# A change to a kernel

A Trainium2 kernel in raw Bass. Each change is traced through the code before it is run; then its result is given, and at the end why.

## The inputs

From the reference program:

~~~python
kernel_name = 'mk_adaln_ffn_d2_seqx_r4_e2e80c'
~~~

The reference program's inputs, by name, type and shape:

~~~text
x: float32 [32, 64, 1024]
cond_512: float32 [32, 128]
L0_cond_weights: float32 [4, 64, 64, 3]
L0_cond_biases: float32 [4, 64]
L0_cond_mod_w: float32 [4, 64, 128]
L0_cond_mod_b: float32 [4, 64]
L0_ffn_A: float32 [64, 16, 1024]
L0_ffn_B: float32 [64, 1024, 16]
L0_ffn_Wr: float32 [64, 1024]
L1_cond_weights: float32 [4, 64, 64, 3]
L1_cond_biases: float32 [4, 64]
L1_cond_mod_w: float32 [4, 64, 128]
L1_cond_mod_b: float32 [4, 64]
L1_ffn_qweight: int32 [128, 1024]
L1_ffn_scales: float32 [1024, 1]
L1_ffn_zeros: float32 [1024, 1]
L1_ffn_bias: float32 [1024]
~~~

## The kernel

This version passes the check below. Parts that the changes do not touch are left out, as marked.

~~~python
from contextlib import ExitStack
import numpy as np
import concourse.bass as bass
import concourse.mybir as mybir
F32 = mybir.dt.float32
F32R = mybir.dt.float32r
I32 = mybir.dt.int32
ALU = mybir.AluOpType
ACT = mybir.ActivationFunctionType
AX = mybir.AxisListType
class Buffers:
    pass
B, C, D = 32, 64, 1024
# ... lines 14 to 21 left out
KT = D // P
# ... lines 23 to 31 left out
def program(nc, t):
    with ExitStack() as outer:
        def sem(name):
            return outer.enter_context(nc.semaphore(name))
        def tensor(stack, name, shape, dt):
            return stack.enter_context(nc.sbuf_tensor(name, shape, dt))
        conv_ps = [outer.enter_context(nc.psum_tensor(f"conv_ps{i}", [P, 512], F32)) for i in range(2)]
        fold_ps = [outer.enter_context(nc.psum_tensor(f"fold_ps{i}", [P, 512], F32)) for i in range(2)]
        prod_ps = [outer.enter_context(nc.psum_tensor(f"prod_ps{i}", [P, 512], F32)) for i in range(2)]
# ... lines 41 to 54 left out
        S = Buffers()
        S.link = sem("link")
        S.edges_clear = sem("edges_clear")
        S.edges_loaded = sem("edges_loaded")
        S.edges_copied = sem("edges_copied")
        S.ident_ready = sem("ident_ready")
        S.eps_ready = sem("eps_ready")
        S.pool_link = sem("pool_link")
        S.style_loaded, S.taps_loaded, S.cols_loaded = sem("style_loaded"), sem("taps_loaded"), sem("cols_loaded")
        S.w1_loaded, S.f3_loaded, S.w2_loaded = sem("w1_loaded"), sem("f3_loaded"), sem("w2_loaded")
        S.down_loaded, S.up_loaded, S.turn_loaded = sem("down_loaded"), sem("up_loaded"), sem("turn_loaded")
        S.down_blurred, S.up_blurred, S.turn_blurred = sem("down_blurred"), sem("up_blurred"), sem("turn_blurred")
        S.hi = {g: sem(f"hi_{g}") for g in ("w1", "f3", "f2", "turn", "w2", "down")}
        S.lo = {g: sem(f"lo_{g}") for g in ("w1", "f3", "f2", "turn", "w2", "down")}
        S.down_ready = sem("down_ready")
        S.scale3_ready = sem("scale3_ready")
        S.a_hi_ready, S.a_lo_ready = sem("a_hi_ready"), sem("a_lo_ready")
        S.style_done = sem("style_done")
        S.style_sq_ready = sem("style_sq_ready")
        S.style_tab_ready = sem("style_tab_ready")
        S.pads_ready = sem("pads_ready")
        S.tiles_cleared = sem("tiles_cleared")
        S.three_ready = sem("three_ready")
        S.head_blurred = {g: sem(f"head_blurred_{g}") for g in ("down", "f2", "turn")}
        S.squares_done = sem("squares_done")
        S.tables_ready = sem("tables_ready")
        S.inner_done = sem("inner_done")
        S.inner_ready = sem("inner_ready")
        S.root_ready = sem("root_ready")
        S.bias4_ready = sem("bias4_ready")
        S.edge_ready = sem("edge_ready")
        S.edge_done = sem("edge_done")
        S.edges_done = sem("edges_done")
        S.fold3_done = sem("fold3_done")
        S.fold_in_hi = sem("fold_in_hi")
        S.fold_in_ready = sem("fold_in_ready")
        S.fold3_ready = sem("fold3_ready")
        S.fold2_done = sem("fold2_done")
        S.fold3_hi = sem("fold3_hi")
        S.fold2_ready = sem("fold2_ready")
        S.fold2_lo = sem("fold2_lo")
        S.sums_reduced = sem("sums_reduced")
        S.cond_done = sem("cond_done")
        S.cond_out = sem("cond_out")
        S.fold2_hi = sem("fold2_hi")
        S.xin_loaded0 = sem("xin_loaded0")
        S.xin_loaded1 = sem("xin_loaded1")
        S.layer1_done = sem("layer1_done")
        S.xin_hi = sem("xin_hi")
        S.xin_split = sem("xin_split")
        S.cond_ready = sem("cond_ready")
        S.layer1_scaled = sem("layer1_scaled")
        S.layer1_hi = sem("layer1_hi")
        S.layer1_ready = sem("layer1_ready")
        S.turned = sem("turned")
        S.xt_hi = sem("xt_hi")
        S.xt_ready = sem("xt_ready")
        S.x1_ready = sem("x1_ready")
        S.hidden_done = sem("hidden_done")
        S.gated = sem("gated")
        S.gated_turned = sem("gated_turned")
        S.hgt_ready = sem("hgt_ready")
        S.out_done = sem("out_done")
        S.top_max = sem("top_max")
        S.exp_ready = sem("exp_ready")
        S.hgt_hi = sem("hgt_hi")
        S.tail = sem("tail")
        S.res_loaded = sem("res_loaded")
        S.slot_loaded = [sem(f"slot_loaded{k}") for k in range(SLOTS)]
        S.rowsum_done = sem("rowsum_done")
        S.rowsum_read = sem("rowsum_read")
        S.biased = sem("biased")
        S.y_ready = sem("y_ready")
        S.x1_stored = sem("x1_stored")
        S.quant_loaded = sem("quant_loaded")
        S.consts_loaded = sem("consts_loaded")
        S.ident_clear = sem("ident_clear")
        S.spread_ready = sem("spread_ready")
        S.y_stored = sem("y_stored")
        S.last_stored = sem("last_stored")
        S.quant_ready = sem("quant_ready")
        S.nibble_ready = sem("nibble_ready")
        S.b_hi_ready = sem("b_hi_ready")
        S.b_lo_ready = sem("b_lo_ready")
        S.a_loaded = [sem(f"a_loaded{k}") for k in range(KT)]
        S.b_loaded = [sem(f"b_loaded{k}") for k in range(KT)]
# ... lines 141 to 148 left out
        def products(out, stationary, hi, lo, moving_hi, moving_lo):
            n = len(stationary)
            for i, w in enumerate(stationary):
                nc.tensor.matmul(out, hi(w), moving_hi(i), start=(i == 0), stop=False)
                nc.tensor.matmul(out, hi(w), moving_lo(i), start=False, stop=False)
                last = nc.tensor.matmul(out, lo(w), moving_hi(i), start=False, stop=(i == n - 1))
# ... lines 155 to 167 left out
        def setup_kept(stack, L, s):
# ... lines 169 to 172 left out
            s.down = T("down", [P, 5, C])
# ... lines 174 to 187 left out
        def setup_edges(stack, L, s):
            T = lambda n, s, d=F32: tensor(stack, f"L{L}_{n}", s, d)
            s.w2_raw, s.turn = T("w2_raw", [P, 2 * P]), T("turn", [P, 8, C])
# ... lines 191 to 228 left out
        tables_ps = (turn_ps[0], fold_ps[0])
        inner_ps = (turn_ps[1], fold_ps[0])
        def style_tensor(pe, L, s):
            pe.wait_ge(S.style_loaded, 16 * (L + 1))
            for l in range(LAYERS):
                last = nc.tensor.matmul(tables_ps[L][:, 64 + l * B:64 + (l + 1) * B], s.mod_wT[:, l, :], s.style_T, start=True, stop=True)
            last.then_inc(S.style_done, 1)
        def squares_tensor(pe, L, s):
            pe.wait_ge(S.style_sq_ready, L + 1)
            for l in range(LAYERS):
                last = nc.tensor.matmul(tables_ps[L][:, 256 + l * B:256 + (l + 1) * B], s.wsum_T[:, l].rearrange("i two o -> i (two o)"),
                                        s.style_sq[0:C, l, :], start=True, stop=True)
            last.then_inc(S.squares_done, 1)
        def inner_tensor(pe, L, s, step):
            pe.wait_ge(S.inner_ready, 2 * L + step + 1)
            nc.tensor.matmul(inner_ps[L][:, step * B:(step + 1) * B], s.wsum_T[:, LAYERS + step].rearrange("i two o -> i (two o)"),
                             (s.bias2, s.inner)[step][0:C, :], start=True, stop=True).then_inc(S.inner_done, 1)
        TURN_TILES = ((4, 7), (0, 3), (6, 5), (2, 1))
        flat2 = lambda w: w[:, :, :].rearrange("p q m -> p (q m)")
        def tile_group(s, group):
            return {"w1": (flat2(w1_hi), flat2(w1_lo), s.w1_raw[:, :]),
                    "f3": (flat2(fold3_hi), flat2(fold3_lo), s.f3_raw[:, :]),
                    "w2": (flat2(s.w2_hi), flat2(s.w2_lo), s.w2_raw[:, :]),
                    "f2": (fold2_hi[:, :], fold2_lo[:, :], flat2(s.up)),
                    "turn": (flat2(s.turn_hi), flat2(s.turn_lo), flat2(s.turn)),
                    "down": (s.down_hi[:, :], s.down_lo[:, :], flat2(s.down))}[group]
        def tile_hi(L, s, group):
            hi, _, raw = tile_group(s, group)
            scale = SCALE if group in ("w1", "f3", "w2") else 1.0
            nc.scalar.activation(hi, raw, ACT.Identity, scale=scale).then_inc(S.hi[group], 1)
        def raw_lo(v, L, s, group):
            hi, lo, raw = tile_group(s, group)
            v.wait_ge(S.hi[group], L + 1)
            nc.vector.scalar_tensor_tensor(out=lo, in0=raw, scalar=SCALE, in1=hi.bitcast(F32), op0=ALU.mult, op1=ALU.subtract).then_inc(S.lo[group], 1)
        def blurred_lo(pool, L, s, group):
            hi, lo, blurred = tile_group(s, group)
            pool.wait_ge(S.hi[group], L + 1)
            nc.gpsimd.tensor_tensor(lo, blurred, hi.bitcast(F32), ALU.subtract).then_inc(S.lo[group], 1)
        def act_down(act, L, s):
            act.wait_ge(S.down_blurred, L)
            nc.scalar.activation(down_T[:, :, :], s.down[:, 1:4, :], ACT.Identity).then_inc(S.down_ready, 1)
        def act_root(act, L, s):
            act.wait_ge(S.squares_done, L + 1)
            if L == 0:
# ... lines 273 to 279 stand in the diff
                pe.wait_ge(S.ident_ready, 1)
                pe.wait_ge(S.three_ready, 1)
                steps = [(s.three, s.down_raw[:, 0:2, :], 0), (s.three, s.down_raw[:, 2:4, :], 1), (ident, s.down_raw[:, 1:2, :], 0),
                         (ident, s.down_raw[:, 0:1, :], 1), (ident, s.down_raw[:, 3:4, :], 1), (ident, s.down_raw[:, 2:3, :], 2)]
            elif group == "f2":
                pe.wait_ge(S.up_loaded, 16)
# ... lines 286 to 291 stand in the diff
                n = blocks.shape[1]
                last = nc.tensor.matmul(head_ps[group][:, first * C:(first + n) * C], w[:, :], blocks.rearrange("p q c -> p (q c)"),
                                        start=(i == 0), stop=(i == len(steps) - 1), skip_group_check=True)
            last.then_inc(S.head_blurred[group], 1)
        def head_tile(s, group):
            return {"f2": (fold2_hi[:, C:5 * C], fold2_lo[:, C:5 * C], head_ps["f2"][:, 0:4 * C], SCALE / 4),
                    "turn": (flat2(s.turn_hi), flat2(s.turn_lo), flat2(s.turn), 1.0),
                    "down": (s.down_hi[:, C:4 * C], s.down_lo[:, C:4 * C], flat2(down_T), 1.0)}[group]
        def head_hi(act, s, group):
            hi, _, whole, scale = head_tile(s, group)
            if group == "down":
                act.wait_ge(S.down_ready, 1)
            elif group == "turn":
                act.wait_ge(S.turn_blurred, 1)
            else:
                act.wait_ge(S.head_blurred[group], 1)
            nc.scalar.activation(hi, whole, ACT.Identity, scale=scale).then_inc(S.hi[group], 1)
        def head_turn(act, s):
            act.wait_ge(S.head_blurred["turn"], 1)
            blocks = head_ps["turn"][:, :].rearrange("p (h j c) -> p h j c", h=2, j=4)
            for n, two in enumerate((slice(0, 4, 3), slice(2, 0, -1))):
                last = nc.scalar.activation(s.turn[:, 4 * n:4 * n + 4, :].rearrange("p (h j) c -> p h j c", h=2), blocks[:, ::-1, two, :],
                                            ACT.Identity, scale=SCALE / 4)
            last.then_inc(S.turn_blurred, 1)
        def head_lo(v, s, group):
            v.wait_ge(S.hi[group], 1)
            v.wait_ge(S.tiles_cleared, 1)
            hi, lo, whole, scale = head_tile(s, group)
            if scale == 1.0:
                last = low(lo, whole, hi)
            else:
                last = nc.vector.scalar_tensor_tensor(out=lo, in0=whole, scalar=scale, in1=hi.bitcast(F32), op0=ALU.mult, op1=ALU.subtract)
            last.then_inc(S.lo[group], 1)
        def head_down(act, s):
            act.wait_ge(S.head_blurred["down"], 1)
            nc.scalar.activation(flat2(down_T), head_ps["down"][:, 0:DOWN_PAIRS * C], ACT.Identity, scale=SCALE / 8).then_inc(S.down_ready, 1)
        pool_links = [0]
        def pool_link(pool, ins):
            pool_links[0] += 1
            ins.then_inc(S.pool_link, 1)
            pool.wait_ge(S.pool_link, pool_links[0])
        def fold_pads(pool, s):
            G = nc.gpsimd
            G.memset(s.down[:, 0:5:4, :], 0.0)
# ... lines 336 to 340 left out
        def blur_down(pool, L, s):
# ... lines 342 to 345 left out
            G.tensor_tensor(s.down[:, 1:4:2, :], s.down_three[:, 0:4:3, :], s.down_raw[:, 1:3, :], ALU.add)
            pool_link(pool, G.tensor_tensor(s.down_sum[:, :, :], s.down_three[:, 1:3, :], s.down_raw[:, 0:4:3, :], ALU.add))
            G.tensor_tensor(s.down[:, 2, :], s.down_sum[:, 0, :], s.down_sum[:, 1, :], ALU.add).then_inc(S.down_blurred, 1)
# ... lines 349 to 356 left out
        def blur_turn(pool, L, s):
# ... lines 358 to 364 left out
            for tile, (first, second) in enumerate(TURN_TILES):
                two = slice(first, second + 1, second - first) if second > first else slice(first, second - 1 if second else None, second - first)
                last = G.tensor_tensor(s.turn[:, 2 * tile:2 * tile + 2, :], s.turn_in[:, two, :], s.turn_out[:, two, :], ALU.add)
# ... lines 368 to 377 left out
        def tap_sums_vector(v, s):
            V = nc.vector
            link(v, V.tensor_reduce(s.wsum_T[:, LAYERS:, 0, :], s.taps[:, 2:4, :, :], AX.X, ALU.add))
            V.tensor_copy(s.wsum_T[:, LAYERS:, 1, :], s.wsum_T[:, LAYERS:, 0, :])
# ... lines 382 to 390 left out
        def tables_vector(v, L, s):
            n = L + 1
            V = nc.vector
            if not L:
                raw_lo(v, 0, s, "f3")
# ... lines 396 to 409 left out
            if L:
                bias_vector(v, L, s)
        def bias_vector(v, L, s):
            V = nc.vector
            st = lambda l: style_tab[:, l, :]
            bi = lambda l: bias_of(s, l)
            V.tensor_scalar(s.bias2[:, :], st(2), bi(1), 2.0, ALU.mult, ALU.mult).then_inc(S.inner_ready, 1)
            V.tensor_scalar(s.edge2[:, :], st(2), bi(1), -0.25, ALU.mult, ALU.mult)
            link(v, V.tensor_scalar(s.bias3[:, :], st(3), bi(2), None, ALU.mult))
# ... lines 419 to 427 left out
        def edge_tensor(pe, L, s, layer):
            flat = lambda ap: ap.rearrange("p s j b -> p s (j b)")
            part = lambda w, k, j: (lambda i: flat(w[k][:, :, i:i + j, :]))
            sides = lambda ps, j: ps[:, 0:2 * j * B].rearrange("p (s j) -> p s j", s=2)
            pe.wait_ge(S.edge_ready, 4 * L + layer + 1)
            pe.wait_ge(S.lo[("w1", "turn", "w2", "down")[layer]], L + 1)
            if layer == 0:
                last = products(sides(prod_ps[0], 3), (0, 1), tiles(w1_hi), tiles(w1_lo), part(s.edge_hi, 0, 3), part(s.edge_lo, 0, 3))
            elif layer == 1:
                for m in range(2):
                    last = products(sides(prod_ps[m], 2), (2 * m, 2 * m + 1), tiles(s.turn_hi), tiles(s.turn_lo), part(s.edge_hi, 1, 2), part(s.edge_lo, 1, 2))
            elif layer == 2:
                last = products(sides(prod_ps[0], 3), (0, 1), tiles(s.w2_hi), tiles(s.w2_lo), part(s.edge_hi, 2, 3), part(s.edge_lo, 2, 3))
            else:
                for side in range(2):
                    one = lambda w: (lambda i: w[3][:, side, i, :])
                    last = products(prod_ps[1][:, side * B:(side + 1) * B], (2 + side, 1 + side, side), windows(s.down_hi), windows(s.down_lo), one(s.edge_hi), one(s.edge_lo))
            last.then_inc(S.edge_done, 1)
        def edge_vector(v, L, s, step):
# ... lines 447 to 465 left out
            if step == 1:
                v.wait_ge(S.edge_done, 4 * L + 1)
                link(v, V.tensor_tensor(s.scaled[:, :, :, :].rearrange("p s j b -> p (s j) b"), prod_ps[0][:, 0:6 * B].rearrange("p (j b) -> p j b", b=B),
# ... lines 469 to 474 left out
            if step == 2:
                v.wait_ge(S.edge_done, 4 * L + 2)
                link(v, V.memset(s.edge[2][:, :, :, :], 0.0))
                for m in range(2):
                    four = s.scaled[:, :, 0:2, :]
                    for side in range(2):
                        last = V.tensor_tensor(four[:, side, :, :], prod_ps[m][:, side * 2 * B:(side + 1) * 2 * B].rearrange("p (j b) -> p j b", b=B), wide(scale2, 2), ALU.mult)
# ... lines 482 to 491 left out
            if step == 3:
                v.wait_ge(S.edge_done, 4 * L + 3)
                six = lambda ap: ap[:, :, :, :].rearrange("p s j b -> p (s j) b")
                link(v, V.tensor_tensor(six(s.scaled), prod_ps[0][:, 0:6 * B].rearrange("p (j b) -> p j b", b=B), wide(scale3, 6), ALU.mult))
                link(v, V.tensor_tensor(six(s.edge[3]), six(s.scaled), wide(s.bias3, 6), ALU.add))
                parts(3)
            if step == 4:
                v.wait_ge(S.edge_done, 4 * L + 4)
                link(v, V.tensor_tensor(cond_edge[:, :, :], prod_ps[1][:, 0:2 * B].rearrange("p (s b) -> p s b", s=2), wide(demod_tab[:, 3, :], 2), ALU.mult))
                V.tensor_scalar(cond_edge[:, :, :], cond_edge[:, :, :], bias_of(s, 3), None, ALU.add).then_inc(S.edges_done, 1)
# ... lines 502 to 530 left out
        def dve_fold_start(v, c, bufs):
            for a in range(2):
                v.wait_ge(S.fold_in_hi, 2 * c + a + 1)
                nc.vector.scalar_tensor_tensor(out=bufs.v_lo[:, :, a, :], in0=down_T[:, :, :], scalar=at(scale3, c, a, bufs),
                                               in1=bufs.v_hi[:, :, a, :].bitcast(F32), op0=ALU.mult, op1=ALU.subtract).then_inc(S.fold_in_ready, 1)
        def pe_fold3(pe, c, bufs, first=False):
            pe.wait_ge(S.fold_in_ready, 2 * c + 2)
            if first:
                pe.wait_ge(S.lo["f3"], bufs.first_sample // B + 1)
# ... lines 540 to 542 left out
            hi, lo = flat(bufs.v_hi), flat(bufs.v_lo)
            for n, first_block in enumerate((1, 0)):
                out = fold_ps[0][:, first_block * P:(first_block + DOWN_PAIRS) * P]
                for i, (w, v) in enumerate(((fold3_hi, hi), (fold3_hi, lo), (fold3_lo, hi))):
                    last = nc.tensor.matmul(out, w[:, n, :], v, start=(n == 0 and i == 0), stop=(n == 1 and i == 2), skip_group_check=True)
            last.then_inc(S.fold3_done, 1)
        def fold3_out(a):
            return fold_ps[0][:, :].rearrange("p (m a i) -> p m a i", m=R_PAIRS, a=2)[:, :, a, :]
        def act_fold3(act, c, bufs, first=False):
# ... lines 552 to 554 left out
            if first and bufs.first_sample:
                act.wait_ge(S.lo["f2"], 2)
# ... lines 557 to 565 left out
        def pe_fold2(pe, c, bufs, first=False):
            pe.wait_ge(S.fold3_ready, 2 * c + 2)
            if first:
                pe.wait_ge(S.lo["f2"], bufs.first_sample // B + 1)
            if not first or bufs.first_sample:
                pe.wait_ge(S.fold2_hi, 2 * c)
                pe.wait_ge(S.fold2_ready, c)
            for n, (tile, m, block) in enumerate(FOLD2):
                out = fold_ps[1][:, block * P:(block + 2) * P]
                for i, (w, r) in enumerate(((fold2_hi, bufs.r_hi), (fold2_hi, bufs.r_lo), (fold2_lo, bufs.r_hi))):
                    last = nc.tensor.matmul(out, windows(w)(tile), r[:, m:R_PAIRS:2, :, :], start=(n == 0 and i == 0),
                                            stop=(n == len(FOLD2) - 1 and i == 2), skip_group_check=True)
            last.then_inc(S.fold2_done, 1)
        def act_fold2(act, c, bufs, first=False):
            act.wait_ge(S.fold2_done, c + 1)
            if not first or bufs.first_sample:
                act.wait_ge(S.cond_done, 2 * c)
            flat = lambda ap: ap.rearrange("p q a m -> p (q a) m")
            blocks = fold_ps[1][:, :].rearrange("p (q o) -> p q o", o=C)
            hi = bufs.e_hi
            nc.scalar.activation(flat(hi[:, :, :, 0:C]), blocks, ACT.Identity).then_inc(S.fold2_hi, 1)
            act.wait_ge(S.fold2_hi, 2 * c + 1)
            nc.scalar.activation(flat(hi[0:C, :, :, C:P]), flat(hi[C:P, :, :, 0:C]).bitcast(F32), ACT.Identity)
            nc.scalar.activation(flat(hi[C:P, 0:E_PAIRS - 1, :, C:P]), flat(hi[0:C, 1:E_PAIRS, :, 0:C]).bitcast(F32), ACT.Identity).then_inc(S.fold2_hi, 1)
        def dve_fold2(v, c, bufs):
            flat = lambda ap: ap.rearrange("p q a m -> p (q a) m")
            blocks = fold_ps[1][:, :].rearrange("p (q o) -> p q o", o=C)
            v.wait_ge(S.fold2_hi, 2 * c + 1)
            lo = bufs.e_lo
            low(flat(lo[:, :, :, 0:C]), blocks, flat(bufs.e_hi[:, :, :, 0:C])).then_inc(S.fold2_lo, 1)
            v.wait_ge(S.fold2_lo, c + 1)
            nc.vector.tensor_copy(flat(lo[0:C, :, :, C:P]), flat(lo[C:P, :, :, 0:C]).bitcast(F32))
            nc.vector.tensor_copy(flat(lo[C:P, 0:E_PAIRS - 1, :, C:P]), flat(lo[0:C, 1:E_PAIRS, :, 0:C]).bitcast(F32)).then_inc(S.fold2_ready, 1)
# ... lines 599 to 615 left out
        def pe_layer1(pe, c, a, bufs, first=False):
            pe.wait_ge(S.xin_split, 2 * c + a + 1)
            if first:
                pe.wait_ge(S.lo["w1"], bufs.first_sample // B + 1)
# ... lines 620 to 631 left out
        def dve_layer1(v, c, a, bufs):
            v.wait_ge(S.layer1_hi, 2 * c + a + 1)
            low(bufs.h_lo[a][0:C, 1:H + 1], conv_ps[a][0:C, :], bufs.h_hi[a][0:C, 1:H + 1])
            low(bufs.h_lo[a][C:P, 2:H + 2], conv_ps[a][C:P, :], bufs.h_hi[a][C:P, 2:H + 2]).then_inc(S.layer1_ready, 1)
        def pe_cond(pe, c, a, bufs):
            if a == 0:
                pe.wait_ge(S.fold2_hi, 2 * c + 2)
                pe.wait_ge(S.fold2_ready, c + 1)
            pe.wait_ge(S.layer1_ready, 2 * c + a + 1)
            cut = lambda w: (lambda q: w[a][:, q:q + H])
            products(conv_ps[a][:, :], (3, 2, 1, 0), tiles(bufs.e_hi[:, :, a, :]), tiles(bufs.e_lo[:, :, a, :]), cut(bufs.h_hi), cut(bufs.h_lo)).then_inc(S.cond_done, 1)
        def act_cond(act, c, a, bufs):
            act.wait_ge(S.cond_done, 2 * c + a + 1)
            act.nop(nofuse=True)
            nc.scalar.activation(bufs.cond[:, a, 1:H - 1], conv_ps[a][:, 1:H - 1], ACT.Identity, bias=at(bias4, c, a, bufs),
                                 scale=at(demod_tab[:, LAYERS - 1, :], c, a, bufs)).then_inc(S.cond_out, 1)
        def act_ends(act, c, a, bufs):
            n = 2 * c + a - bufs.first_sample
            ends = cond_edge[:, :, n:n + 1] if isinstance(n, int) else cond_edge[:, :, bass.ds(n, 1)]
            nc.scalar.activation(bufs.cond[:, a, 0:H:H - 1], ends.rearrange("p s u -> p (s u)"), ACT.Identity).then_inc(S.cond_ready, 1)
# ... lines 652 to 660 left out
        def pe_turn(pe, f, bufs, packed):
            for a in range(2):
                pe.wait_ge(S.cond_ready, 2 * f + a + 1)
                for j in range(4):
                    cols = slice(j, H, 4) if packed else slice(j * P, (j + 1) * P)
                    last = nc.tensor.transpose(turn_ps[a][:, j * P:(j + 1) * P], bufs.cond[:, a, cols], ident[:, :])
                last.then_inc(S.turned, 1)
        def act_turn(act, f, bufs):
            for a in range(2):
                act.wait_ge(S.turned, 2 * f + a + 1)
                nc.scalar.activation(bufs.xt_hi[:, :, a * C:(a + 1) * C], turn_ps[a][:, :].rearrange("p (k o) -> p k o", k=KT),
                                     ACT.Identity).then_inc(S.xt_hi, 1)
        def dve_turn(v, f, bufs):
            for a in range(2):
                v.wait_ge(S.xt_hi, 2 * f + a + 1)
                low(bufs.xt_lo[:, :, a * C:(a + 1) * C], turn_ps[a][:, :].rearrange("p (k o) -> p k o", k=KT),
                    bufs.xt_hi[:, :, a * C:(a + 1) * C]).then_inc(S.xt_ready, 1)
        hidden_ps = (prod_ps[0], prod_ps[1], turn_ps[1])
        def pe_hidden_hi(pe, f, n, bufs):
# ... lines 680 to 684 left out
            for k in range(KT):
# ... lines 686 to 689 left out
        def pe_hidden_lo(pe, f, n, bufs):
            cols = slice(*GROUPS[n])
            out = hidden_ps[n][:, 0:cols.stop - cols.start]
            for k in range(KT):
                if n == 0:
                    pe.wait_ge(S.a_lo_ready, k + 1)
                last = nc.tensor.matmul(out, bufs.xt_hi[:, k, :], bufs.a_lo[:, k, cols], start=False, stop=(k == KT - 1))
            last.then_inc(S.hidden_done, 1)
        def pe_hidden(pe, f, n, bufs):
# ... lines 699 to 703 left out
            for k in range(KT):
                nc.tensor.matmul(out, bufs.xt_hi[:, k, :], bufs.a_hi[:, k, cols], start=(k == 0), stop=False)
                nc.tensor.matmul(out, bufs.xt_hi[:, k, :], bufs.a_lo[:, k, cols], start=False, stop=False)
                last = nc.tensor.matmul(out, bufs.xt_lo[:, k, :], bufs.a_hi[:, k, cols], start=False, stop=(k == KT - 1))
# ... lines 708 to 714 left out
        def pe_adapter_out(pe, f, bufs, n, first=False):
            pe.wait_ge(S.hgt_ready, 2 * f + 2)
            cols = slice(n * 512, (n + 1) * 512)
            for k in range(KT):
                if first and n == 0:
                    pe.wait_ge(S.b_lo_ready, k + 1)
                nc.tensor.matmul(prod_ps[n][:, :], bufs.xt_hi[:, k, :], bufs.b_hi[:, k, cols], start=(k == 0), stop=False)
                nc.tensor.matmul(prod_ps[n][:, :], bufs.xt_hi[:, k, :], bufs.b_lo[:, k, cols], start=False, stop=False)
                last = nc.tensor.matmul(prod_ps[n][:, :], bufs.xt_lo[:, k, :], bufs.b_hi[:, k, cols], start=False, stop=(k == KT - 1))
# ... lines 724 to 766 left out
        def dve_first_residual(v, f, bufs):
            v.wait_ge(S.res_loaded, 16 * (f + 1))
            for n in range(2):
                cols = slice(n * 512, (n + 1) * 512)
                v.wait_ge(S.out_done, 2 * f + n + 1)
                nc.vector.scalar_tensor_tensor(out=bufs.res[:, cols], in0=prod_ps[n][:, :], scalar=bufs.norm[:, 2:3], in1=bufs.res[:, cols],
# ... lines 773 to 782 left out
        def pe_quant(pe, f, n, bufs, apart=False):
# ... lines 784 to 788 left out
            for k in range(KT):
                nc.tensor.matmul(prod_ps[n][:, :], bufs.xt_hi[:, k, :], bufs.quant[:, k, cols], start=(k == 0), stop=False)
                last = nc.tensor.matmul(prod_ps[n][:, :], bufs.xt_lo[:, k, :], bufs.quant[:, k, cols], start=False, stop=(k == KT - 1))
# ... lines 792 to 795 left out
        def dve_second_residual(v, f, bufs, last=False):
# ... lines 797 to 803 left out
            for n, cols in enumerate(halves):
                v.wait_ge(S.out_done, 2 * f + n + 1)
                nc.vector.tensor_tensor(bufs.scaled[:, cols], prod_ps[n][:, :], bufs.scales[:, cols], ALU.mult).then_inc(S.x1_ready, 1)
# ... lines 807 to 812 left out
        set0, set1 = Buffers(), Buffers()
# ... lines 814 to 816 left out
        buf0 = level_buffers(conv, 0)
        T0 = lambda n, s, d=F32: tensor(level0, n, s, d)
        buf0.a_hi = T0("a_hi", [P, KT, NE + KR], F32R)
        with ExitStack() as stage:
            a_raw = tensor(stage, "a_raw", [P, KT, NE + KR], F32)
        buf0.a_lo = T0("a_lo", [P, KT, NE + KR], F32R)
        buf0.scores, buf0.rest, buf0.rest2 = T0("scores", [P, NE]), T0("rest", [P, NE]), T0("rest2", [P, NE])
        buf0.chosen = buf0.rest
        buf0.gate_exp, buf0.gate, buf0.top = T0("gate_exp", [P, NE]), T0("gate", [P, NE]), T0("top", [P, 2 * 8])
        buf0.neg_max, buf0.norm = T0("neg_max", [P, 1]), T0("norm", [P, 3])
        buf0.cond = T0("cond0", [P, 2, H])
# ... lines 828 to 831 left out
        buf0.b_hi = T0("b_hi", [P, KT, D], F32R)
# ... lines 833 to 837 left out
        with ExitStack() as stage:
            b_raw = tensor(stage, "b_raw", [P, KT, D], F32)
        buf0.b_lo = T0("b_lo", [P, KT, D], F32R)
        buf0.xt, buf0.res = T0("xt0", [P, KT, 2, P], F32R), T0("res0", [P, D])
        buf0.xt_hi, buf0.xt_lo = buf0.xt[:, :, 0, :], buf0.xt[:, :, 1, :]
        setup_inputs(level0, 1, set1)
        setup_kept(level0, 1, set1)
        buf0.gated = buf0.cond[:, :, :].rearrange("p a h -> p (a h)")
# ... lines 846 to 856 left out
        quant = T1("quant", [P, KT, D], F32R)
# ... lines 858 to 860 left out
        for n, b in enumerate(buf1):
# ... lines 862 to 864 left out
            b.xt_hi, b.xt_lo = T1(f"xt_hi1{n}", [P, KT, P], F32R), T1(f"xt_lo1{n}", [P, KT, P], F32R)
# ... lines 866 to 870 left out
        def act_a(act, first, end):
            act_chunks(act, first, end, S.a_loaded, a_raw, buf0.a_hi, S.a_hi_ready)
        def act_b(act, first, end):
            act_chunks(act, first, end, S.b_loaded, b_raw, buf0.b_hi, S.b_hi_ready)
        def dve_a(v, first, end):
            for k in range(first, end):
                v.wait_ge(S.a_hi_ready, k + 1)
                low(buf0.a_lo[:, k, :], a_raw[:, k, :], buf0.a_hi[:, k, :]).then_inc(S.a_lo_ready, 1)
# ... lines 879 to 900 left out
        def _(sp):
# ... lines 902 to 909 left out
            for k in range(KT):
# ... lines 911 to 916 left out
            for group in ("w1", "f3", "f2", "turn", "w2", "down"):
                sp.wait_ge(S.lo[group], 1)
            for k in range(KT):
# ... lines 920 to 955 left out
        def _(pool):
# ... lines 957 to 985 left out
            blurred_lo(pool, 1, set1, "f2")
# ... lines 987 to 990 left out
            blur_turn(pool, 1, set1)
            for group in ("turn", "down"):
                blurred_lo(pool, 1, set1, group)
            pool.wait_ge(S.x1_ready, 2 * NPAIR + 1)
            pool.dma_start(x_scratch[NPAIR - 1], buf0.res[:, :]).then_inc(S.x1_stored, 16)
            pool.wait_ge(S.x1_stored, 16 * NPAIR)
            pool.wait_ge(S.edges_copied, 1)
            def load_residual(f, slot):
                pool.dma_start(buf1[slot].res[:, :], x_scratch[f - NPAIR]).then_inc(S.slot_loaded[slot], 16)
            def add_bias(slot, loads):
                b = buf1[slot]
                pool.wait_ge(S.slot_loaded[slot], 16 * loads)
                nc.gpsimd.tensor_tensor(b.res[:, :], b.res[:, :], b.bias[:, :], ALU.add).then_inc(S.biased, 1)
            def store_output(f, slot):
                pool.wait_ge(S.y_ready, f - NPAIR + 1)
                pool.dma_start(out_pairs[f - NPAIR], buf1[slot].res[:, :]).then_inc(S.y_stored, 16)
            for f in range(FIRST, FIRST + SLOTS):
                load_residual(f, f % SLOTS)
            pool.wait_ge(S.consts_loaded, 16 * 3)
            pool.wait_ge(S.edges_done, 2)
            add_bias(FIRST % SLOTS, 1)
            with pool.Fori(0, (END - FIRST - 1 - AHEAD) // SLOTS) as n:
                for j in range(SLOTS):
                    f = SLOTS * n + (FIRST + j)
                    slot = (FIRST + j) % SLOTS
                    add_bias((slot + 1) % SLOTS, n + (1 if j + 1 < SLOTS else 2))
                    store_output(f, slot)
                    pool.wait_ge(S.y_stored, 16 * (f - NPAIR) + 16)
                    load_residual(f + SLOTS, slot)
            for f in range(END - 1 - AHEAD, END - 1):
                add_bias((f + 1) % SLOTS, (f + 1 - FIRST) // SLOTS + 1)
                store_output(f, f % SLOTS)
                if f + SLOTS < END:
                    pool.wait_ge(S.y_stored, 16 * (f - NPAIR) + 16)
                    load_residual(f + SLOTS, f % SLOTS)
            pool.wait_ge(S.y_stored, 16 * (NPAIR - 1))
        @block.tensor
        def _(pe):
            style_tensor(pe, 0, set0)
            head_blur(pe, set0, "down")
            squares_tensor(pe, 0, set0)
            pe_layer1(pe, 0, 0, buf0, True)
# ... lines 1033 to 1045 stand in the diff
            pe.wait_ge(S.ident_ready, 1)
            pe.wait_ge(S.spread_ready, 2)
            def first_step(i, first, conv=buf0):
                c = i + 1
                second = conv is not buf0
                pe_layer1(pe, c, 0, conv, second)
# ... lines 1052 to 1059 stand in the diff
                    for n in range(3):
                        pe_hidden_lo(pe, i, n, buf0)
                else:
                    pe_turn(pe, i, buf0, False)
                    pe_layer1(pe, c, 1, conv)
                    pe_fold3(pe, c, conv, second)
                    pe_hidden(pe, i, 0, buf0)
                    pe_fold2(pe, c, conv, second)
            def first_products(i, first=False, conv=buf0):
                c = i + 1
                pe_cond(pe, c, 0, conv)
                pe_gated_turn(pe, i, buf0)
                pe_cond(pe, c, 1, conv)
            def first_pair(i, first):
                first_step(i, first)
                if not first:
                    for n in (1, 2):
                        pe_hidden(pe, i, n, buf0)
                first_products(i)
                for n in range(2):
                    pe_adapter_out(pe, i, buf0, n, first)
            first_pair(0, True)
            with pe.Fori(1, NPAIR - 2) as i:
                first_pair(i, False)
            f = NPAIR - 2
            first_step(f, False)
            style_tensor(pe, 1, set1)
            for n in (1, 2):
                pe_hidden(pe, f, n, buf0)
            first_products(f)
            squares_tensor(pe, 1, set1)
            for n in range(2):
                pe_adapter_out(pe, f, buf0, n)
            slot = lambda f: buf1[f % SLOTS]
            f, c = NPAIR - 1, NPAIR
            first_step(f, False, slot(c))
            inner_tensor(pe, 1, set1, 0)
            for n in (1, 2):
                pe_hidden(pe, f, n, buf0)
            inner_tensor(pe, 1, set1, 1)
            first_products(f, conv=slot(c))
            pe.wait_ge(S.bias4_ready, 2)
            pe_fold3(pe, c + 1, slot(c + 1))
            pe_adapter_out(pe, f, buf0, 0)
            pe_fold2(pe, c + 1, slot(c + 1))
# ... lines 1105 to 1109 left out
            pe_cond(pe, c, 0, slot(c))
            pe_cond(pe, c, 1, slot(c))
            pe.wait_ge(S.x1_ready, 2 * NPAIR + 1)
            edge_tensor(pe, 1, set1, 0)
            c = NPAIR + 2
            pe_fold2(pe, c, slot(c))
            pe_layer1(pe, c, 0, slot(c))
            edge_tensor(pe, 1, set1, 1)
            pe_layer1(pe, c, 1, slot(c))
            pe_fold3(pe, c + 1, slot(c + 1))
            for a in range(2):
                pe_cond(pe, c, a, slot(c))
            i, c = NPAIR, NPAIR + AHEAD
            pe_fold2(pe, c, slot(c))
            pe_layer1(pe, c, 0, slot(c))
            edge_tensor(pe, 1, set1, 2)
            pe_layer1(pe, c, 1, slot(c))
            edge_tensor(pe, 1, set1, 3)
            pe_cond(pe, c, 0, slot(c))
            pe_turn(pe, i, slot(i), True)
            pe_cond(pe, c, 1, slot(c))
            pe.wait_ge(S.quant_ready, KT)
# ... lines 1132 to 1134 left out
            def second_step(i, bufs, after=None):
# ... lines 1136 to 1138 left out
                pe_turn(pe, i, bufs, True)
# ... lines 1140 to 1142 left out
                pe_fold2(pe, c, bufs)
                pe_quant(pe, i, 1, bufs)
                pe_rowsum(pe, i, bufs, turn_ps[0])
                pe_cond(pe, c, 0, bufs)
                if after:
                    pe.wait_ge(S.rowsum_read, i - NPAIR + 2)
                    pe_turn(pe, i + 1, after, True)
                pe_cond(pe, c, 1, bufs)
# ... lines 1151 to 1156 left out
                second_step(f, slot(f), slot(f + 1) if j == SLOTS - 1 else None)
            f = END - AHEAD
            pe.wait_ge(S.cond_out, 2 * END - 1)
            pe_rowsum(pe, f, slot(f), conv_ps[0])
            pe_quant(pe, f, 0, slot(f), True)
            pe_turn(pe, f + 1, slot(f + 1), True)
            pe_quant(pe, f, 1, slot(f), True)
            pe.wait_ge(S.cond_out, 2 * END)
            pe_rowsum(pe, f + 1, slot(f + 1), conv_ps[1])
            pe_quant(pe, f + 1, 0, slot(f + 1), True)
            pe_turn(pe, f + 2, slot(f + 2), True)
            pe_quant(pe, f + 1, 1, slot(f + 1), True)
            pe.wait_ge(S.rowsum_read, f - NPAIR + 2)
            pe_rowsum(pe, f + 2, slot(f + 2), conv_ps[0])
            pe_quant(pe, f + 2, 0, slot(f + 2), True)
            pe_quant(pe, f + 2, 1, slot(f + 2), True)
        @block.scalar
        def _(act):
            def edge_tiles(L, s):
                act.wait_ge(S.turn_blurred, L + 1)
                tile_hi(L, s, "turn")
                act.wait_ge(S.w2_loaded, 16 * (L + 1))
                tile_hi(L, s, "w2")
                tile_hi(L, s, "down")
            def ready(L):
                act.wait_ge(S.bias4_ready, L + 1)
                act.wait_ge(S.edges_done, L + 1)
            def split(c, bufs, first=False):
                for a in range(2):
                    act_split(act, c, a, bufs, first)
            nc.scalar.preload_act_table(ACT.Sqrt)
            act.wait_ge(S.w1_loaded, 16)
            tile_hi(0, set0, "w1")
            head_down(act, set0)
            act.wait_ge(S.pads_ready, 1)
            split(0, buf0, True)
            act.wait_ge(S.f3_loaded, 16)
            tile_hi(0, set0, "f3")
            act_root(act, 0, set0)
            act_fold_start(act, 0, buf0, True)
            head_hi(act, set0, "f2")
            act.wait_ge(S.tables_ready, 1)
# ... lines 1199 to 1230 stand in the diff
                    act_fold2(act, c, conv)
                    act_exp(act, i, buf0)
                    act_b(act, 4, KT)
                else:
                    act_turn(act, i, buf0)
                    act_layer1(act, c, 0, conv)
                    act_fold3(act, c, conv, second)
                    act_layer1(act, c, 1, conv)
                    act_exp(act, i, buf0)
                    act_fold2(act, c, conv)
            def first_pair(i, first=False):
                c = i + 1
                if not first:
                    act_fold_start(act, c, buf0)
                first_step(i, first)
                act_gated_turn(act, i, buf0)
                for a in range(2):
                    act_cond(act, c, a, buf0)
                    act_ends(act, c, a, buf0)
                split(c + 1, buf0)
            first_pair(0, True)
            with act.Fori(1, NPAIR - 2) as i:
                first_pair(i)
            f, c = NPAIR - 2, NPAIR - 1
            act_fold_start(act, c, buf0)
            first_step(f, False)
            act.wait_ge(S.w1_loaded, 32)
            tile_hi(1, set1, "w1")
            act.wait_ge(S.f3_loaded, 32)
            tile_hi(1, set1, "f3")
            act_gated_turn(act, f, buf0)
            for a in range(2):
                act_cond(act, c, a, buf0)
                act_ends(act, c, a, buf0)
            split(NPAIR, buf1[NPAIR % SLOTS], True)
            act_root(act, 1, set1)
            act_down(act, 1, set1)
            act.wait_ge(S.up_blurred, 1)
            tile_hi(1, set1, "f2")
            nc.scalar.preload_act_table(ACT.Exp)
            slot = lambda f: buf1[f % SLOTS]
# ... lines 1272 to 1278 left out
            for a in range(2):
                act_cond(act, c, a, slot(c))
# ... lines 1281 to 1285 left out
            act_fold2(act, c, slot(c))
# ... lines 1287 to 1292 left out
            act_cond(act, c, 0, slot(c))
            act.wait_ge(S.edges_copied, 1)
            act_nibbles(act, 6, KT)
            act_cond(act, c, 1, slot(c))
            c = NPAIR + 2
            act_fold_start(act, c + 1, slot(c + 1))
            act_fold2(act, c, slot(c))
# ... lines 1300 to 1303 left out
            for a in range(2):
                act_cond(act, c, a, slot(c))
            c = NPAIR + AHEAD
            act_fold2(act, c, slot(c))
            act_layer1(act, c, 0, slot(c))
            act_layer1(act, c, 1, slot(c))
            act.wait_ge(S.edges_done, 2)
            for f in range(NPAIR, NPAIR + AHEAD):
                for a in range(2):
                    act_ends(act, f, a, slot(f))
            act_turn(act, NPAIR, slot(NPAIR))
            act.wait_ge(S.sums_reduced, 1)
            for a in range(2):
                act_cond(act, c, a, slot(c))
                act_ends(act, c, a, slot(c))
            split(c + 1, slot(c + 1))
            act_fold_start(act, c + 1, slot(c + 1))
            def second_step(i, bufs, last=False):
                c = i + AHEAD
                act_turn(act, i, bufs)
                act_layer1(act, c, 0, bufs)
                act_fold3(act, c, bufs)
                act_layer1(act, c, 1, bufs)
                act_fold2(act, c, bufs)
                if not last:
                    split(c + 1, bufs)
                    act_fold_start(act, c + 1, bufs)
                for a in range(2):
                    act_cond(act, c, a, bufs)
                    act_ends(act, c, a, bufs)
                    if last and a == 0:
                        act_turn(act, i + 1, slot(i + 1))
            loops = (END - FIRST - 1 - AHEAD) // SLOTS
            with act.Fori(0, loops - 1) as n:
                for j in range(SLOTS):
                    second_step(SLOTS * n + (FIRST + 1 + j), buf1[(FIRST + 1 + j) % SLOTS])
            for j in range(SLOTS):
                f = FIRST + 1 + SLOTS * (loops - 1) + j
                second_step(f, slot(f), last=(j == SLOTS - 1))
            for f in range(END - AHEAD + 1, END):
                act_turn(act, f, slot(f))
        @block.vector
        def _(v):
            v.sem_inc(S.x1_ready, 1)
            v.sem_inc(S.rowsum_read, 1)
            for a in range(2):
                nc.vector.memset(x_in[a][0:C, H:H + 1], 0.0)
                pads = nc.vector.memset(x_in[a][C:P, 0:1], 0.0)
            pads.then_inc(S.pads_ready, 1)
            def split(c, bufs, first=False):
                for a in range(2):
                    dve_split(v, c, a, bufs, first)
            dve_pads(v, conv)
            sums_vector(v, 0, set0)
            style_vector(v, 0, set0)
            raw_lo(v, 0, set0, "w1")
# ... lines 1360 to 1394 stand in the diff
                    dve_layer1(v, c, 0, conv)
                    dve_fold3(v, c, conv)
                    dve_layer1(v, c, 1, conv)
            def first_gates(i, first=False, conv=buf0):
                if first:
                    dve_fold2(v, i + 1, conv)
                dve_route(v, i, buf0)
                dve_gate(v, i, 0, buf0)
                if first:
                    dve_b(v, 0, 2)
                else:
                    dve_fold2(v, i + 1, conv)
            def first_pair(i, first=False):
                c = i + 1
                if not first:
                    dve_fold_start(v, c, buf0)
                first_step(i, first)
                first_gates(i, first)
                for n in (1, 2):
                    dve_gate(v, i, n, buf0)
                if first:
                    dve_b(v, 2, KT)
                dve_gated_turn(v, i, buf0)
                split(c + 1, buf0)
                dve_first_residual(v, i, buf0)
            first_pair(0, True)
            with v.Fori(1, NPAIR - 2) as i:
                first_pair(i)
            slot = lambda f: buf1[f % SLOTS]
            f, c = NPAIR - 2, NPAIR - 1
            dve_fold_start(v, c, buf0)
            first_step(f)
            sums_vector(v, 1, set1)
            first_gates(f)
            for n in (1, 2):
                dve_gate(v, f, n, buf0)
            style_vector(v, 1, set1)
            raw_lo(v, 1, set1, "w1")
            raw_lo(v, 1, set1, "f3")
            dve_gated_turn(v, f, buf0)
            split(NPAIR, slot(NPAIR), True)
            tables_vector(v, 1, set1)
            dve_fold_start(v, NPAIR, slot(NPAIR))
# ... lines 1438 to 1442 left out
            dve_fold_start(v, c + 1, slot(c + 1))
# ... lines 1444 to 1454 left out
            dve_fold2(v, c, slot(c))
            dve_fold_start(v, c + 1, slot(c + 1))
            dve_nibbles(v, 4, 5)
            dve_layer1(v, c, 0, slot(c))
# ... lines 1459 to 1461 left out
            dve_layer1(v, c, 1, slot(c))
            edge_vector(v, 1, set1, 0)
            dve_nibbles(v, 6, KT)
# ... lines 1465 to 1467 left out
            edge_vector(v, 1, set1, 1)
            dve_fold_start(v, c + 1, slot(c + 1))
            raw_lo(v, 1, set1, "w2")
            dve_fold2(v, c, slot(c))
            for a in range(2):
                dve_layer1(v, c, a, slot(c))
# ... lines 1474 to 1476 left out
            edge_vector(v, 1, set1, 2)
            dve_fold2(v, c, slot(c))
            edge_vector(v, 1, set1, 3)
            dve_layer1(v, c, 0, slot(c))
            edge_vector(v, 1, set1, 4)
            dve_layer1(v, c, 1, slot(c))
# ... lines 1483 to 1487 left out
            dve_fold_start(v, c + 1, slot(c + 1))
            dve_rowsum(v, f, slot(f), turn_ps[0])
            dve_second_residual(v, f, slot(f))
            def second_step(i, bufs, last=False):
                c = i + AHEAD
                dve_turn(v, i, bufs)
                dve_layer1(v, c, 0, bufs)
                dve_fold3(v, c, bufs)
                dve_layer1(v, c, 1, bufs)
                dve_reduce(v, i, bufs)
                dve_fold2(v, c, bufs)
                if last:
                    dve_reduce(v, i + 1, slot(i + 1))
                else:
                    split(c + 1, bufs)
                    dve_fold_start(v, c + 1, bufs)
# ... lines 1504 to 1529 left out
def level_arrays(cond, w, biases, mod_w, mod_b):
# ... lines 1531 to 1538 left out
    return {
        "head": head, "cols": cols, "taps": w.transpose(2, 0, 1, 3),
        "w1": same(0), "w2": same(2),
        "f3": flat(halves(lambda g: by_out(2, [2 * n + f - g for n in range(2) for f in range(2)]))),
        "up": halves(lambda j: by_in(1, [m - 3 + j for m in (2, 4, 3, 5)])),
        "down": halves(lambda j: by_in(3, [m - 3 + j for m in (5, 4, 3, 2)])),
        "turn": halves(lambda g: by_out(1, [m - 2 + 2 * g for m in range(5)])),
    }
def lay_out(inputs):
# ... lines 1548 to 1557 left out
    rows = lambda m: m.reshape(m.shape[0], KT // 2, P, 2).transpose(2, 1, 3, 0).reshape(P, KT, m.shape[0])
    out["adapter_in"] = np.concatenate([rows(a["L0_ffn_Wr"]), rows(a["L0_ffn_A"].transpose(1, 0, 2).reshape(KR, D))], axis=2)
    b = polyphase(a["L0_ffn_B"].transpose(0, 2, 1))
    out["adapter_out"] = b.reshape(NE, KT, 2, D).transpose(2, 0, 1, 3).reshape(P, KT, D)
# ... lines 1562 to 1579 left out
~~~

## The check

Each version is built for the chip and then run in the instruction-level simulator with its race detector on. The run must end, and the outputs must be finite and agree with the reference within bounds. A version can fail by a data race, a semaphore race, a deadlock, NaN or inf, wrong values, a read of memory that it has not written, or a refusal by the build. The simulator fills memory that was never written with NaN and refuses most reads of bytes that still belong to an earlier tile.

## Change 1, to the kernel above

~~~diff
--- before.py
+++ after.py
@@ -273,7 +273,7 @@
                 act.wait_ge(S.eps_ready, 1)
             nc.scalar.activation(s.root[:, :], tables_ps[L][:, 256:256 + LAYERS * B], ACT.Sqrt, bias=eps_col[:, 0:1],
                                  scale=SCALE * SCALE).then_inc(S.root_ready, 1)
-        head_ps = {"down": fold_ps[1], "f2": prod_ps[1], "turn": prod_ps[0]}
+        head_ps = {"down": fold_ps[1], "f2": prod_ps[1], "turn": prod_ps[1]}
         def head_blur(pe, s, group):
             if group == "down":
                 pe.wait_ge(S.down_loaded, 16)
@@ -286,6 +286,7 @@
                 steps = [(ident, s.up[:, 1:5, :], 0), (s.three, s.up[:, 1:3, :], 1), (s.three, s.up[:, 3:5, :], 1)]
             else:
                 pe.wait_ge(S.turn_loaded, 16)
+                pe.wait_ge(S.lo["f2"], 1)
                 raw = s.turn_raw[:, 3:8, :]
                 steps = [(ident, raw, 0), (s.three, raw, 1), (s.three, raw, 2), (ident, raw, 3)]
             for i, (w, blocks, first) in enumerate(steps):
@@ -1033,13 +1034,12 @@
             head_blur(pe, set0, "f2")
             pe_layer1(pe, 0, 1, buf0, True)
             pe_fold3(pe, 0, buf0, True)
+            edge_tensor(pe, 0, set0, 0)
+            pe_fold2(pe, 0, buf0, True)
+            inner_tensor(pe, 0, set0, 0)
             head_blur(pe, set0, "turn")
-            inner_tensor(pe, 0, set0, 0)
-            pe_fold2(pe, 0, buf0, True)
-            pe.wait_ge(S.lo["turn"], 1)
-            edge_tensor(pe, 0, set0, 0)
+            pe_cond(pe, 0, 0, buf0)
             inner_tensor(pe, 0, set0, 1)
-            pe_cond(pe, 0, 0, buf0)
             edge_tensor(pe, 0, set0, 1)
             pe_cond(pe, 0, 1, buf0)
             edge_tensor(pe, 0, set0, 2)
@@ -1052,8 +1052,8 @@
                 if first:
                     edge_tensor(pe, 0, set0, 3)
                     pe_layer1(pe, c, 1, conv)
+                    pe_turn(pe, i, buf0, False)
                     pe_fold3(pe, c, conv)
-                    pe_turn(pe, i, buf0, False)
                     for n in range(3):
                         pe_hidden_hi(pe, i, n, buf0)
                     pe_fold2(pe, c, conv)
@@ -1199,32 +1199,32 @@
             act_layer1(act, 0, 0, buf0)
             act_fold3(act, 0, buf0, True)
             act_layer1(act, 0, 1, buf0)
+            act_fold2(act, 0, buf0, True)
             head_turn(act, set0)
             head_hi(act, set0, "turn")
-            act_fold2(act, 0, buf0, True)
             act.wait_ge(S.w2_loaded, 16)
             tile_hi(0, set0, "w2")
             head_hi(act, set0, "down")
             split(1, buf0)
             act.wait_ge(S.bias4_ready, 1)
+            act_cond(act, 0, 0, buf0)
             act_a(act, 0, 2)
-            act_cond(act, 0, 0, buf0)
-            act_a(act, 2, 4)
             act_cond(act, 0, 1, buf0)
             act_fold_start(act, 1, buf0)
-            act_a(act, 4, 5)
-            act.wait_ge(S.edges_done, 1)
-            for a in range(2):
-                act_ends(act, 0, a, buf0)
             nc.scalar.preload_act_table(ACT.Exp)
+            act_a(act, 2, 3)
             def first_step(i, first, conv=buf0):
                 c = i + 1
                 second = conv is not buf0
                 if first:
-                    act_a(act, 5, 6)
                     act_layer1(act, c, 0, conv)
+                    act_a(act, 3, 4)
+                    act.wait_ge(S.edges_done, 1)
+                    for a in range(2):
+                        act_ends(act, 0, a, buf0)
+                    act_a(act, 4, 5)
                     act_turn(act, i, buf0)
-                    act_a(act, 6, KT)
+                    act_a(act, 5, KT)
                     act_fold3(act, c, conv)
                     act_layer1(act, c, 1, conv)
                     act_b(act, 0, 4)
@@ -1360,35 +1360,35 @@
             split(0, buf0, True)
             tables_vector(v, 0, set0)
             dve_fold_start(v, 0, buf0)
-            tap_sums_vector(v, set0)
-            bias_vector(v, 0, set0)
             head_lo(v, set0, "f2")
             edge_vector(v, 0, set0, 0)
             dve_fold3(v, 0, buf0)
+            tap_sums_vector(v, set0)
+            bias_vector(v, 0, set0)
             dve_layer1(v, 0, 0, buf0)
+            edge_vector(v, 0, set0, 1)
+            dve_fold2(v, 0, buf0)
             inner_vector(v, 0, set0, 0)
+            dve_layer1(v, 0, 1, buf0)
             head_lo(v, set0, "turn")
-            dve_layer1(v, 0, 1, buf0)
-            dve_fold2(v, 0, buf0)
             inner_vector(v, 0, set0, 1)
-            edge_vector(v, 0, set0, 1)
+            raw_lo(v, 0, set0, "w2")
+            edge_vector(v, 0, set0, 2)
             split(1, buf0)
-            raw_lo(v, 0, set0, "w2")
             head_lo(v, set0, "down")
+            edge_vector(v, 0, set0, 3)
+            dve_fold_start(v, 1, buf0)
             dve_a(v, 0, 1)
-            edge_vector(v, 0, set0, 2)
-            dve_fold_start(v, 1, buf0)
-            dve_a(v, 1, 2)
-            edge_vector(v, 0, set0, 3)
-            dve_a(v, 2, 4)
             edge_vector(v, 0, set0, 4)
             def first_step(i, first=False, conv=buf0):
                 c = i + 1
                 if first:
                     dve_layer1(v, c, 0, conv)
+                    dve_a(v, 1, 2)
                     dve_turn(v, i, buf0)
-                    dve_a(v, 4, KT)
+                    dve_a(v, 2, 5)
                     dve_fold3(v, c, conv)
+                    dve_a(v, 5, KT)
                     dve_layer1(v, c, 1, conv)
                 else:
                     dve_turn(v, i, buf0)
~~~

### Trace

1. Diff in order.
   - `head_ps["turn"]` moves from `prod_ps[0]` to `prod_ps[1]`, the bank "f2" uses.
   - `head_blur` "turn" gains `pe.wait_ge(S.lo["f2"], 1)`.
   - PE start: `edge_tensor` 0 and `pe_fold2` move ahead of `inner_tensor` 0 and the turn blur. The explicit wait on `S.lo["turn"]` goes, and `pe_cond(0,0)` now precedes `inner_tensor` 1.
   - PE first step: `pe_turn` goes before `pe_fold3(1)`; banks `turn_ps` and `fold_ps[0]`.
   - ACT: `act_fold2(0)` goes before `head_turn`. The `act_a` chunks are recut. The wait on `edges_done` and `act_ends` go after `act_layer1(1,0)`.
   - DVE: `head_lo` f2 and edge step 0 precede `tap_sums_vector` and `bias_vector`; edge steps 1 to 4 move earlier; the `dve_a` chunks are recut.

2. Can the turn blur overwrite f2's result in `prod_ps[1]`? The readers are ACT `head_hi(act, set0, "f2")`, which increments `S.hi["f2"]`, and DVE `head_lo`, which waits for that hi and reads `whole` again. `last.then_inc(S.lo[group], 1)` comes at the end of the second read. The new wait for lo 1 therefore orders both readers before the write. The Trainium skill's page on PSUM says an increment attached to an engine instruction fires on its completion and that two engines in one bank and quadrant collide; this increment is of that kind.

3. Who writes `prod_ps[1]` after the turn blur? `edge_tensor` 1 does, with m = 1. It waits `S.lo["turn"]` ≥ 1. The only PSUM reader of the blur is `head_turn`, which posts `turn_blurred`; then `head_hi`, then `head_lo`, run from `s.turn` in SBUF. The chain turn_blurred → hi → lo closes it.

4. Does `edge_tensor` 0 lose something with the removed `pe.wait_ge(S.lo["turn"], 1)`? That wait protected `prod_ps[0]` while it held the blur. Now nothing printed uses `prod_ps[0]` earlier: style and squares write `turn_ps[0]`, inner writes `turn_ps[1]`, f2 writes `prod_ps[1]`. Its operands have their own waits, edge_ready 1 and lo w1 1. Layer 1, which reads `s.turn_hi`, repeats the turn wait inside.

5. `prod_ps[0]` through the edge chain: edge 0 writes it; DVE step 1 reads it after edge_done 1 and produces edge_ready 2; edge 1 waits 2 and writes both banks; step 2 reads both after edge_done 2; edge 2 waits edge_ready 3; step 3 reads bank 0; edge 3 waits 4 and writes bank 1; step 4 reads it. Each write follows the previous read.

6. Is there a cycle at the start?
   - DVE f2 lo needs ACT `head_hi` f2 and the PE f2 blur, both early.
   - Edge step 0 gives edge_ready 1. `dve_fold3(0)` needs ACT fold3 from PE fold3, which precedes edge 0 on PE.
   - DVE step 1 needs edge_done 1; PE edge 0 needs only step 0 and w1. No loop.
   - `dve_fold2(0)` needs fold2_hi 1; ACT fold2 needs `pe_fold2`, which needs fold3_ready 2 (DVE already past) and lo f2.
   - ACT reaches fold2 before `head_turn`; PE reaches fold2 before the turn blur. The orders agree.

7. Middle part. `inner_tensor` 0 needs inner_ready 1 from `bias_vector`, which DVE issues before `dve_layer1(0,0)`. `tap_sums_vector` still runs right ahead of `bias_vector`, so `wsum_T[LAYERS:]` is written as before. The turn blur then feeds ACT. DVE waits in `head_lo` turn, having done `inner_vector` 0, so inner_ready is 2 for `inner_tensor` 1. `pe_cond(0,0)` needs fold2_hi 2, fold2_ready 1 and layer1_ready 1, all earlier on ACT and DVE. `inner_vector` 1 gets inner_done 2 and supplies bias4_ready, before which ACT stands after w2, down and split 1. `raw_lo` w2 and step 2 need ACT hi w2 and PE edge 1, both reachable. Nothing blocks.

8. Later part. ACT `act_cond(0,1)` needs cond_done 2; PE cond(0,1) follows edge 1. DVE `dve_fold_start(1)` needs fold_in_hi 3 and 4, from ACT after `act_cond(0,1)`. `dve_a(0,1)` needs a_hi_ready 1, from `act_a(0,2)` before that. Step 4 needs edge 3, which needs edge_ready 4 (step 3) and lo down, both done. In between PE runs `pe_layer1(1,0)`, needing xin_split 3 from the DVE split ahead of step 3. ACT's wait for edges_done 1 then passes, as `act_layer1(1,0)` depends on PE work preceding edge 3.

9. `pe_turn(0)` waits cond_ready 1 and 2 from `act_ends`; PE has only issued edge 3 and `pe_layer1(1,1)` by then, so no hold-up. ACT does `act_turn` before `act_fold3(1)`, the same order as PE now. DVE `dve_turn` follows `dve_a(1,2)`; chunks 2 to 4 need a_hi_ready 5, reached before `act_turn`; chunks 5 up to KT = 8 come from `act_a(5, KT)`. DVE covers 0–1, 1–2, 2–5, 5–8; ACT 0–2, 2–3, 3–4, 4–5, 5–8. No chunk is missing or repeated.

10. Does `pe_turn` overwrite `turn_ps[1]` under `inner_vector` 1? cond_ready follows ACT's bias4_ready wait, itself after that read. The hidden products into `prod_ps[1]` follow `pe_turn`, hence edges_done, hence step 4's read.

11. Does an early `act_layer1(1,0)` overwrite `h_hi[0]` under `pe_cond(0,0)`? ACT has waited for cond_done 1 in `act_cond(0,0)`. The reuse of `conv_ps[0]` by `pe_layer1(1,0)` rests on waits in left-out lines, not altered.

12. The SP waits for every `S.lo` group before the b loads, possibly over set0's space. On DVE everything that preceded `head_lo` down before still precedes it: tap sums, bias, both inner steps, step 1, w2. On ACT, `act_b` still follows the edges_done wait. Nothing printed now reads set0 raw data later relative to that gate.

13. Does edge step 0 read something that `bias_vector` or `tap_sums_vector` writes? The printed outputs are `bias2`, `edge2`, `bias3` and the last rows of `wsum_T`, by name for later layers; printed steps 2 onward use them. Step 0's body is left out, so this stays the one open point, with no printed line against it.

14. No shape or allocation is new. The riskiest new access is the turn blur into `prod_ps[1]`, closed by `pe.wait_ge(S.lo["f2"], 1)` before it and by the lo turn wait in `edge_tensor` after it. The queues' orders agree throughout, so the forecast is a pass, with the unseen step 0 as the remaining risk.

Verdict before the run: it passes the check (chance of passing: 83 in 100).

### Result

The version passed the check.

## Why change 1 passed

A near version failed with a data race:

~~~text
RaceCondition: Single-core race (core 0)
WRITE(L0_wsum_T) without proper synchronization with prior op READ(L0_wsum_T) which is PE instruction #57, but this WRITE is only synchronized with PE instructions through #35.
Prior Instruction I-488 :  PE Matmult wait:S[inner_ready]>=1 out=[dt.float32@turn_ps1_set:[[512, 128], [1, 32]]] in=[dt.float32@L0_bias2_set:[[32, 64], [1, 32]], dt.float32@L0_wsum_T_set+512:[[768, 64], [1, 128]]] start_tensor_calc=True stop_tensor_calc=True tile_size=(64, 128) tile_position=(0, 0)  update:S[inner_done]++1
[cut]
~~~

From that version to this one:

~~~diff
--- before.py
+++ after.py
@@ -1364,6 +1364,6 @@
             edge_vector(v, 0, set0, 0)
             dve_fold3(v, 0, buf0)
+            tap_sums_vector(v, set0)
             bias_vector(v, 0, set0)
-            tap_sums_vector(v, set0)
             dve_layer1(v, 0, 0, buf0)
             edge_vector(v, 0, set0, 1)
~~~

One place that could break was the moved pair on the vector queue: `tap_sums_vector(v, set0)` and then `bias_vector(v, 0, set0)`. `tap_sums_vector` writes `s.wsum_T[:, LAYERS:, 0, :]` and copies it to the second half. `bias_vector` opens with the `s.bias2` operation that carries `.then_inc(S.inner_ready, 1)`, and `inner_tensor` step 0 waits only for that count before its matmul reads both `s.wsum_T[:, LAYERS + step]` and `s.bias2`. So the table must be written before the increment, which says nothing about later writes.

The near version has the two calls swapped. Its message names the pair: a WRITE of `L0_wsum_T` against the READ by I-488, a PE matmul with `wait:S[inner_ready]>=1` whose inputs are `L0_bias2` and `L0_wsum_T` at +512. The write was ordered only through PE instruction #35, and the read is #57. The matmul may thus read the table before it is written. The kernel before the change had the same protecting order, tap sums before bias.

The rule, that an increment covers only earlier work, comes from the code and the message. The reuse of `prod_ps[1]` is closed separately by the added `pe.wait_ge(S.lo["f2"], 1)`.

On a chip. No chip run of this version is shown, and a pass in the simulator leaves that open.

The trace in hindsight. The forecast was right. Step 7 decided it: "`tap_sums_vector` still runs right ahead of `bias_vector`" is the order whose reversal the near version's message punishes, though step 14 ranked the turn blur into `prod_ps[1]` as riskiest. One sentence of step 13 is too wide: it says that printed steps 2 onward use `bias2`, `edge2`, `bias3` and the last rows of `wsum_T`, but of these only `s.bias3` stands in a printed edge step, step 3; `bias2` and those rows of `wsum_T` are read by `inner_tensor`, and no printed line reads `edge2`. The recounts hold: `fold_in_hi` 3 and 4, `xin_split` 3, `a_hi_ready` 5 for chunk 4, and both chunk lists cover 0 to 8.

Several steps rested on left-out bodies: 5 and 13 on `edge_vector`, 7 and 10 on `inner_vector` and the `bias4_ready` increment, 6 on `dve_fold3`, 11 on waits in `pe_layer1`. Step 13's doubt, whether edge step 0 needs bias or tap sums, is settled in the simulator by the pass.

To carry over. When setup calls on one engine are reordered, find every buffer that another engine reads after a single semaphore count, and check that all compute writes whose values that read takes come before the compute instruction that carries that increment, not only the write that carries it.
